# A change to a kernel

A Trainium2 kernel in raw Bass. Each change is traced through the code before it is run; then its result is given, and at the end why.

## The kernel

This version passes the check below. Parts that the changes do not touch are left out, as marked.

~~~python
import concourse.bass as bass
from concourse import mybir
from contextlib import ExitStack
B, D, HW = 16, 64, 256
HALF = B // 2
G = HALF
T = 2 * HW
HID, NODES, NE = 128, 64, 9
NODE = {"A": (0, 32), "B": (32, 48), "C": (48, 64)}
EDGES = [("A", "B"), ("B", "A"), ("A", "C"), ("C", "A"), ("B", "C"), ("C", "B"), ("A", "A"), ("B", "B"), ("C", "C")]
INNER, ST = 128, 16
BLK = INNER // ST
# ... lines 13 to 18 stand in the diff
EPS = 1e-5
R, _at = {}, 0
for _name, _n in (("b1", EXP * KC), ("bl", NE), ("b_in", 2), ("b_conv", 1), ("b_dt", 1),
                  ("b_out", 1), ("b2", EXP), ("cb2", 1), ("ln_g", EXP), ("ln_b", EXP)):
    R[_name] = _at
    _at += _n
# ... lines 25 to 38 stand in the diff
    return v.broadcast_to([*v.shape[:axis], n, *v.shape[axis + 1:]])
def build(nc, x, cW1, cb1, Wl, bl, Wr, Wf, bf, cW2, cb2, W_in, b_in, W_conv, b_conv, A_log, W_bc, b_bc,
# ... lines 41 to 44 left out
    AX = mybir.AxisListType.X
    dt_dram = nc.dram_tensor("dt_scratch", (2, BLK, NBLK, T), fp32, kind="Internal").ap()
    u_dram = nc.dram_tensor("u_scratch", (2, BLK, NBLK, T), fp32, kind="Internal").ap()
    ctx = ExitStack()
    with ctx:
        def sb(name, shape, dt=fp32):
            return ctx.enter_context(nc.sbuf_tensor(name, shape, dt))
        S = {n: ctx.enter_context(nc.semaphore(n)) for n in SEMS}
        def since(eng, name, count):
            if count <= 0:
                return
            eng.wait_ge(S[name], count)
        def so_far(g, ahead):
            return min(g + ahead, G)
# ... lines 59 to 69 left out
        ident = sb("ident", [128, 128])
# ... lines 71 to 73 left out
        gsel = sb("gsel", [128, NBLK])
        mask8 = sb("mask8", [128, BLK])
# ... lines 76 to 81 stand in the diff
        cols = sb("cols", [128, NROWS])
        bbc = sb("bbc", [2, ST])
        bbx = sb("bbx", [2, ST, BLK])
# ... lines 85 to 94 stand in the diff
        Aexp = sb("Aexp", [128, NBLK])
        Wbcs = sb("Wbcs", [128, 2 * ST])
        Wrep = sb("Wrep", [128, 2, ST, BLK])
        Wdts = sb("Wdts", [128, INNER])
        Wouts = sb("Wouts", [128, D])
        Wrt = sb("Wrt", [128, 2, EXP])
        brs = sb("brs", [128, EXP])
        W1H = sb("W1H", [128, EXP, FH], f32r)
        W1L = sb("W1L", [128, EXP, FH], f32r)
        W2s = sb("W2s", [128, EXP, KC, D])
# ... lines 105 to 112 stand in the diff
        rl = sb("rl", [128, T])
        u = rl
        dts = sb("dts", [128, 2, T])
# ... lines 116 to 122 stand in the diff
        sq2 = sb("sq2s", [128, HW])
        rs2 = sb("rs2s", [128, HW])
        rqs = sb("rqs", [128, HW])
        tns = sb("tns", [128, HW])
        xnt2 = sb("xnt2", [64, T])
# ... lines 128 to 133 stand in the diff
        hb = sb("hb", [128, 4, T])
        mes = sb("mes", [128, 4, HW])
# ... lines 136 to 150 left out
        Wrs_raw, at = within(buf0, 0, [NE, 2, HID])
        Wls, at = within(buf0, at, [NE, 2, HID])
        hT, at = within(buf0, at, [2, B, NODES])
        Wrsum, at = within(buf1, 0, [3, 2, HID])
        rT, at = within(buf1, at, [B, NODES])
        selWf, at = within(buf1[0:32], at, [EXP, 2, 64])
        Wfs, at = within(buf1, at, [HW])
        bfs, at = within(buf1, at, [HW])
        Wcv, at = within(buf1, at, [INNER])
        Asel, at = within(buf1, at, [ST, BLK])
        cb1s, at = within(buf1, at, [NODES])
        cW1bd, at = within(buf1, at, [2 * NODES])
        rows, at = within(buf1[0:NROWS], at, [128])
        assert at <= NBLK * T
        P = ctx.enter_context(nc.psum_tensor("P", [128, 8, 512], fp32))
        BB = 2
        XD, XA, XB, XC, YS = 3, 4, 5, 6, 7
        v = nc.vector
        a_ = nc.scalar
        pe = nc.tensor
        gp = nc.gpsimd
        def node_edges(t):
            return [i for i, (_, d) in enumerate(EDGES) if d == t]
        xv = x.rearrange("(h b) d l w -> h d b (l w)", h=2)
# ... lines 175 to 181 stand in the diff
            sp_.wait_ge(S["u"], g + 1)
            sp_.dma_start(u_dram[p].rearrange("e j t -> j e t"), u[:, :]).then_inc(S["u_out"], 16)
            if g == 0:
                sp_.wait_ge(S["res_ready"], 4)
            for c in range(CHUNKS):
# ... lines 187 to 193 stand in the diff
        def sp_out(sp_, g, p):
            sp_.wait_ge(S["acc"], EXP * (g + 1))
# ... lines 196 to 198 left out
        def _(sp_):
# ... lines 200 to 242 left out
            sp_out(sp_, G - 1, 1)
            sp_.wait_ge(S["out_sem"], 32 * G)
        def step_input(eng, by, g, p):
# ... lines 246 to 256 stand in the diff
            if n == 0:
                eng.wait_ge(S["cs"], g + 1)
            at = (SLOTS * g + n) % RING
            gp.tensor_tensor(hs[:, at, :, :], hs[:, at, :, :],
                             rep(Cs[:, p, :], 1, 2), ALU.mult).then_inc(S["cm"], 1)
        def pool_acc(eng, g, p, e):
# ... lines 263 to 265 left out
                prev = t1[:, p, :]
            else:
# ... lines 268 to 273 stand in the diff
            gp.memset(ident[:, :], 0.0).then_inc(S["k_zero"], 1)
            gp.memset(avg_m[:, :], 0.0).then_inc(S["k_zero"], 1)
            gp.memset(cW2bd[:, :], 0.0).then_inc(S["k_zero"], 1)
            gp.memset(Wrt[:, :, :], 0.0).then_inc(S["k_zero"], 1)
            gp.memset(pair_m[:, :], 0.5).then_inc(S["k_zero"], 1)
# ... lines 279 to 285 stand in the diff
            gp.affine_select(out=ident[:, :], in_=ident[:, :], compare_op=ALU.not_equal, fill=1.0, base=0,
                             pattern=[[-1, 128]], channel_multiplier=1).then_inc(S["k_ident"], 1)
# ... lines 288 to 297 left out
            gp.affine_select(out=gsel[:, :], in_=gsel[:, :], compare_op=ALU.is_ge, fill=0.0, base=BLK - 1,
                             pattern=[[BLK, NBLK]], channel_multiplier=-1).then_inc(S["k_sel"], 1)
            gp.affine_select(out=selWf[:, :, :, :], in_=selWf[:, :, :, :], compare_op=ALU.not_equal, fill=1.0, base=-EXP,
                             pattern=[[-1, EXP], [-2 * EXP, 2], [0, 64]], channel_multiplier=1).then_inc(S["k_sel"], 1)
# ... lines 302 to 311 stand in the diff
                gp.tensor_tensor(Wrsum[:, ti], Wrs_raw[:, e0], Wrs_raw[:, e1], ALU.add).then_inc(S["wrs_ready"], 1)
            eng.wait_ge(S["wrs_ready"], 3)
            for ti, t in enumerate("ABC"):
                gp.tensor_tensor(Wrsum[:, ti], Wrsum[:, ti], Wrs_raw[:, node_edges(t)[2]], ALU.add).then_inc(S["wrs_ready"], 1)
            eng.wait_ge(S["ld_ffn"], 32)
            eng.wait_ge(S["cols_ev"], 1)
            gp.tensor_tensor(W1g[:, :, :], W1r[:, :, :], rep(cols[:, R["ln_g"]:R["ln_g"] + EXP], 2, FH),
# ... lines 319 to 324 stand in the diff
                q = 1 - p
                def weighted(lo):
                    if prev is not None:
                        for e in range(lo, lo + 2):
                            pool_acc(eng, prev, q, e)
                pool_slot(eng, i, p, 0)
                if nxt is not None:
# ... lines 332 to 353 stand in the diff
            eng.wait_ge(S["cen1"], g + 1)
            since(eng, "var1", g)
# ... lines 356 to 362 stand in the diff
        def act_siluz(eng, g):
            eng.wait_ge(S["z_mm"], g + 1)
            since(eng, "c_rep_mm", g - 1)
# ... lines 366 to 376 left out
        def act_softplus(eng, g):
            eng.wait_ge(S["sp_abs"], g + 1)
            a_.activation(sp[:, :], sp[:, :], ACT.Exp, scale=-1.0).then_inc(S["sp_exp"], 1)
            eng.wait_ge(S["sp_exp"], g + 1)
            a_.activation(sp[:, :], sp[:, :], ACT.Ln, bias=onet[:, 0:1]).then_inc(S["sp_ln"], 1)
        def act_c(eng, g, p):
# ... lines 383 to 394 stand in the diff
            a_.activation(sq2[:, :], P[:, XB, 0:HW], ACT.Square).then_inc(S["sq2"], 1)
# ... lines 396 to 408 left out
        def act_wt(eng, g):
            eng.wait_ge(S["wtr"], 2 * (g + 1))
            since(eng, "wb_mm", EXP * g)
            a_.activation(wT[:, :], P[0:32, XD, 0:HW], ACT.Copy).then_inc(S["wtc"], 1)
        def act_wb(eng, g, r):
            eng.wait_ge(S["wb_mm"], EXP * g + 2 * r + 2)
            if r == 0:
                since(eng, "me", EXP * g)
            a_.activation(wbs[:, 2 * r:2 * r + 2, :].rearrange("p e f -> p (e f)"), P[:, YS, :], ACT.Copy).then_inc(S["wb"], 1)
# ... lines 418 to 423 left out
        def _(eng):
            for ap, src, sem in ((Wcv[:, :], W_conv, "ld_wssm"), (Als[:, :], A_log, "ld_wssm"), (Wins[0:64, :], W_in, "ld_wssm"),
                                 (Wins[64:128, :], W_in, "ld_wssm"), (Wbcs[:, :], W_bc, "ld_wssm"), (Wdts[:, :], W_dt, "ld_wssm"),
# ... lines 427 to 433 stand in the diff
            a_.activation(grs[:, :], gvar[:, :], ACT.Exp, scale=-0.5).then_inc(S["gn_rs"], 1)
            eng.wait_ge(S["prep1"], 4)
            eng.wait_ge(S["wmt_ev"], 2)
# ... lines 437 to 443 left out
            def body(i, p, nxt, nxt2, prev):
                q = 1 - p
                if nxt2 is not None:
                    act_lnA1(eng, nxt2)
# ... lines 448 to 485 stand in the diff
            act_siluz(eng, 0)
            act_silug(eng, 0)
            a_.preload_act_table_set("natural_log_exp_and_others")
# ... lines 489 to 493 left out
            a_.preload_act_table_set("silu_and_others")
            act_siluz(eng, 1)
            act_silug(eng, 1)
# ... lines 497 to 503 stand in the diff
            act_lnF2(eng, G - 1)
            act_router(eng, G - 1)
# ... lines 506 to 515 stand in the diff
            if n == 0:
                eng.wait_ge(S["b_mm"], g + 1)
            if n % 2 == 0:
                eng.wait_ge(S[f"u_in{c}"], 16 * (g + 1))
            since(eng, "scan", SLOTS * g + n)
# ... lines 521 to 544 stand in the diff
            since(eng, "u_out", 16 * g)
            v.tensor_scalar(rl[:, :], P[:, XA, :], bdt, 0.0, ALU.add, ALU.max).then_inc(S["sp_relu"], 1)
# ... lines 547 to 559 left out
        def dve_xn2(eng, g):
            eng.wait_ge(S["rq"], g + 1)
            since(eng, "xl2", g)
            for h in range(2):
                q = slice(64 * h, 64 * h + 64)
                v.tensor_tensor(xnt2[:, HW * h:HW * h + HW], P[q, XB, 0:HW], rqs[q, :], ALU.mult).then_inc(S["xn2"], 1)
            eng.wait_ge(S["xn2"], 2 * (g + 1))
            since(eng, "f1", EXP * KC * g)
            v.tensor_copy(X2[0:64, :], xnt2[:, :]).then_inc(S["xh2"], 1)
# ... lines 569 to 586 stand in the diff
            eng.wait_ge(S["ms1"], g + 1)
            v.tensor_tensor(rt[:, 4], rt[:, 3], bc(1), ALU.is_equal).then_inc(S["o1"], 1)
            eng.wait_ge(S["o1"], g + 1)
            v.scalar_tensor_tensor(out=rt[:, 5], in0=rt[:, 4], scalar=-2.0, in1=rt[:, 2], op0=ALU.mult, op1=ALU.add).then_inc(S["e2"], 1)
            eng.wait_ge(S["e2"], g + 1)
            v.tensor_reduce(rv[:, 2], rt[:, 5], AX, ALU.max).then_inc(S["m2"], 1)
            eng.wait_ge(S["m2"], g + 1)
            v.tensor_tensor(rt[:, 6], rt[:, 5], bc(2), ALU.is_equal).then_inc(S["s2"], 1)
            v.tensor_scalar(rv[:, 4], rv[:, 2], 1.0, None, ALU.add).then_inc(S["den"], 1)
            eng.wait_ge(S["s2"], g + 1)
            v.tensor_tensor(rt[:, 7], rt[:, 6], rank[:, :, :], ALU.mult).then_inc(S["s2r"], 1)
            eng.wait_ge(S["den"], g + 1)
            v.reciprocal(rv[:, 5], rv[:, 4]).then_inc(S["rden"], 1)
            eng.wait_ge(S["s2r"], g + 1)
# ... lines 601 to 619 stand in the diff
                eng.wait_ge(S["wb"], EXP // 2 * g + e // 2 + 1)
            since(eng, "acc", EXP * g + max(e - 3, 0))
            v.scalar_tensor_tensor(out=mes[:, e % 4, :], in0=P[:, (XC, XD)[e // 2 % 2], HW * (e % 2):HW * (e % 2) + HW],
# ... lines 623 to 625 left out
        def _(eng):
# ... lines 627 to 647 left out
            v.tensor_reduce(mask8[:, :], ident[:, :].rearrange("p (j e) -> p e j", e=BLK), AX, ALU.add).then_inc(S["k_mask"], 1)
            eng.wait_ge(S["ld_wssm"], 160)
            eng.wait_ge(S["k_mask"], 1)
            v.tensor_tensor(Asel[:, :, :], rep(Als[:, :], 2, BLK), rep(mask8[:, :], 1, ST), ALU.mult).then_inc(S["a_selx"], 1)
# ... lines 652 to 661 left out
            v.tensor_copy(bbx[:, :, :], rep(bbc[:, :], 2, BLK)).then_inc(S["bbx"], 1)
# ... lines 663 to 668 left out
            for ti, t in enumerate("ABC"):
                lo, hi = NODE[t]
                v.tensor_scalar(mu[:, ti], mu[:, ti], 1.0 / (hi - lo), None, ALU.mult).then_inc(S["mu_ready"], 1)
            eng.wait_ge(S["prep1"], 4)
            v.tensor_copy(bbcol[:, :], P[:, 7, 208:210]).then_inc(S["bbcol"], 1)
            v.tensor_copy(cols[:, :], P[:, 7, 0:NROWS]).then_inc(S["cols_ev"], 1)
            for h in range(2):
                v.tensor_copy(WmT2[:, h, :], P[:, 7, 128:192]).then_inc(S["wmt_ev"], 1)
            eng.wait_ge(S["cols_ev"], 1)
            for ti, t in enumerate("ABC"):
                e0, e1, e2 = (R["bl"] + i for i in node_edges(t))
                v.tensor_tensor(blsum[:, ti:ti + 1], cols[:, e0:e0 + 1], cols[:, e1:e1 + 1], ALU.add).then_inc(S["bls_ready"], 1)
            eng.wait_ge(S["bls_ready"], 3)
            for ti, t in enumerate("ABC"):
                e2 = R["bl"] + node_edges(t)[2]
# ... lines 684 to 696 stand in the diff
            for i in range(2):
                v.tensor_copy(Wrep[:, i], rep(Wbcs[:, ST * i:ST * i + ST], 2, BLK)).then_inc(S["wbr"], 1)
# ... lines 699 to 703 left out
            for ti, t in enumerate("ABC"):
                lo, hi = NODE[t]
                n = hi - lo
                bank, at = ((4, 0), (5, 0), (5, B * n))[ti]
# ... lines 708 to 711 left out
                v.tensor_copy(selS[:, k, BLK * k:BLK * k + BLK], mask8[:, :]).then_inc(S["k_selu"], 1)
            eng.wait_ge(S["k_sel"], 6)
            v.tensor_copy(selW[:, :, :], selWf[:, :, :, :].rearrange("p e h d -> p e (h d)")).then_inc(S["k_selw"], 1)
# ... lines 715 to 732 left out
            def body(i, p, nxt, nxt2, prev):
# ... lines 734 to 748 left out
                if nxt2 is not None:
# ... lines 750 to 775 stand in the diff
                body(i, i % 2, i + 1 if i + 1 < G else None, i + 2 if i + 2 < G else None, i - 1 if i > 0 else None)
            dve_gate(eng, G - 1)
# ... lines 778 to 782 left out
            for e in range(EXP):
                dve_expert(eng, G - 1, e)
        def pe_sum(eng, g, k):
# ... lines 786 to 791 stand in the diff
                last = pe.matmul(P[32 * q:32 * q + 32, YS, :], selS[:, k, :], hs[:, (SLOTS * g + n) % RING, q % 2, :],
                                 start=(k == 0), stop=(k == 3))
            last.then_inc(S["ysum"], 1)
        def pe_cenA(eng, g, bank=XD):
            since(eng, "me", EXP * (g - 3))
            pe.matmul(P[:, bank, 0:HW], cen_m[:, :], res[:, slice(g * HW, g * HW + HW)], start=True, stop=True).then_inc(S["cen1"], 1)
        def pe_varA(eng, g, bank=XD):
# ... lines 799 to 814 stand in the diff
        def pe_b(eng, g):
            eng.wait_ge(S["xc"], g + 1)
# ... lines 817 to 822 left out
        def pe_po(eng, g):
# ... lines 824 to 826 left out
            for h in range(2):
                last = pe.matmul(P[64 * h:64 * h + 64, XC, 0:HW], Wouts[:, :], ygs[:, HW * h:HW * h + HW], start=True, stop=True)
            last.then_inc(S["po"], 1)
        def pe_cenF(eng, g, p):
            eng.wait_ge(S["t1"], g + 1)
            since(eng, "gl", EXP * KC * g)
            pe.matmul(P[:, XB, 0:HW], cen_m[:, :], t1[:, p, :], start=True, stop=True).then_inc(S["cen2"], 1)
# ... lines 834 to 848 stand in the diff
        def pe_wb(eng, g, r):
            if r == 0:
                eng.wait_ge(S["wtc"], g + 1)
            else:
                eng.wait_ge(S["wb"], EXP // 2 * g + r)
            for e in (2 * r, 2 * r + 1):
                pe.matmul(P[:, YS, HW * (e % 2):HW * (e % 2) + HW], selW[:, e, :], wT[:, :],
                          start=True, stop=True).then_inc(S["wb_mm"], 1)
        def pe_f1(eng, g, r):
            e, k = r // KC, r % KC
# ... lines 859 to 866 stand in the diff
            pe.matmul(P[:, bank, :], W1H[:, e, 128 * k:128 * k + 128], X2[:, :], start=True, stop=False)
            pe.matmul(P[:, bank, :], W1L[:, e, 128 * k:128 * k + 128], X2[:, :], start=False, stop=True).then_inc(S["f1"], 1)
        def pe_f2(eng, g, r):
# ... lines 870 to 878 left out
            for h in range(2):
                last = pe.matmul(P[64 * h:64 * h + 64, (XC, XD)[pair % 2], HW * (e % 2):HW * (e % 2) + HW], W2s[:, e, k, :],
                                 hb[:, r % 4, HW * h:HW * h + HW], start=(k == 0), stop=(k == KC - 1))
            last.then_inc(S["f2"], 1)
        def pe_pair(eng, g, p):
            if p < EXP:
                pe_f1(eng, g, 2 * p)
                pe_f1(eng, g, 2 * p + 1)
            if p > 0:
                pe_f2(eng, g, 2 * p - 2)
# ... lines 889 to 895 stand in the diff
            eng.wait_ge(S["gn_agg"], HALF)
# ... lines 897 to 901 left out
            def features(fh):
                for b in range(HALF):
                    if fh == 0:
                        eng.wait_ge(S["gn_out"], b + 1)
                    last = pe.matmul(P[:, 2 * fh + b // 4, 128 * (b % 4):128 * (b % 4) + 128], gn[:, b, 128 * fh:128 * fh + 128],
# ... lines 907 to 935 left out
            for ti, t in enumerate("ABC"):
                todo = [(i, fh) for i in node_edges(t) for fh in range(2)]
                for n, (i, fh) in enumerate(todo):
                    last = pe.matmul(P[:, 6, B * ti:B * ti + B], Wls[:, i, fh, :], mu[:, "ABC".index(EDGES[i][0]), fh, :],
# ... lines 940 to 942 left out
            def outputs(c):
                eng.wait_ge(S["r_ready"], c // 2 + 1)
                for b in range(2 * c, 2 * c + 2):
                    for h in range(2):
                        last = pe.matmul(P[64 * h:64 * h + 64, c, HW * (b % 2):HW * (b % 2) + HW], rT[:, HALF * h + b, :], Wfs[:, :],
# ... lines 948 to 952 left out
            outputs(0)
# ... lines 954 to 966 stand in the diff
            mixed(3)
            pe_varA(eng, 0, XA)
# ... lines 969 to 978 left out
            for e in range(EXP):
                for k in range(KC):
                    last = pe.matmul(P[:, XB, KC * e + k:KC * e + k + 1], W1r[0:64, e, 128 * k:128 * k + 128],
# ... lines 982 to 984 left out
            pe_projg(eng, 1)
# ... lines 986 to 991 stand in the diff
                    pe_varA(eng, nxt2)
                if prev is not None:
                    pe_po(eng, prev)
                    pe_warm(eng, 2)
# ... lines 996 to 1035 stand in the diff
                    eng.wait_ge(S["k_selw"], 1)
                    eng.wait_ge(S["ld_dup"], 64)
# ... lines 1038 to 1042 left out
            pe_cenF(eng, G - 1, 1)
            pe_warm(eng, 4)
# ... lines 1045 to 1060 stand in the diff
        ('L1_attn_W_in', 'W_in'), ('L1_attn_b_in', 'b_in'), ('L1_attn_W_conv', 'W_conv'), ('L1_attn_b_conv', 'b_conv'),
        ('L1_attn_A_log', 'A_log'), ('L1_attn_W_bc', 'W_bc'), ('L1_attn_b_bc', 'b_bc'), ('L1_attn_W_dt', 'W_dt'),
# ... lines 1063 to 1080 left out
~~~

## The check

Each version is built for the chip and then run in the instruction-level simulator with its race detector on. The run must end, and the outputs must be finite and agree with the reference within bounds. A version can fail by a data race, a semaphore race, a deadlock, NaN or inf, wrong values, a read of memory that it has not written, or a refusal by the build. The simulator fills memory that was never written with NaN and refuses most reads of bytes that still belong to an earlier tile.

## Change 1, to the kernel above

~~~diff
--- before.py
+++ after.py
@@ -13,6 +13,8 @@
 NBLK = INNER // BLK
 SLOTS = NBLK // 2
 CHUNKS = 4
+BY_PE = (12, 13, 14, 15)
+EXP_ORDER = (0, 1, 2, 3, 4, 5, 6, 7, 8, 12, 9, 10, 13, 11, 14, 15)
 EXP, FH = 8, 256
 KC = FH // 128
 NROWS = EXP * KC + NE + 2 + 1 + 1 + 1 + EXP + 1 + EXP + EXP
@@ -25,14 +27,14 @@
 assert _at == NROWS
 SEMS = """ld_x0 ld_x1 ld_rows ld_wgn ld_wr ld_wl ld_wf ld_wssm ld_ffn ld_dup
 gn_stat gn_agg gn_avg gn_dev gn_dsq gn_var gn_ln gn_rs gn_out
-k_zero k_ident k_sel k_misc k_selu k_selw k_mask k_cw1 bbx bbcol
+k_zero k_ident k_sel k_misc k_selu k_seld k_selw k_mask k_cw1 bbx bbcol
 ht_mm ht_ev mu_ready wrs_ready o_mm c_mm bls_ready c_ev r_add r_ready out_mm out_ev y_mm res_ready
-prep1 cols_ev wmt_ev a_exp a_neg a_selx prep2 wz_hi wz_lo bz b1c wbr ffn_g ffn_h ffn_l
-cen1 sq1 var1 ln1 rs1 xn1 xh1 xl1 z_mm g_mm xc sg
-dtz_mm b_mm c_rep_mm sp_abs sp_exp sp_ln sp_relu cs dt u dt_out u_out dt_in0 dt_in1 dt_in2 dt_in3 u_in0 u_in1 u_in2 u_in3 col0 aexp
+prep1 cols_ev wmt_ev a_exp a_neg a_selx prep2 wz bz b1c wbr ffn_g ffn_h ffn_l
+cen1 sq1 var1 ln1 rs1 xn1 z_mm g_mm xc sg
+dtz_mm b_mm c_rep_mm sp_abs sp_exp sp_ln sp_relu cs dt u dt_out u_out dt_in0 dt_in1 dt_in2 dt_pe u_in0 u_in1 u_in2 u_in3 col0 aexp
 bm scan cm ysum
 yg po t1 cen2 sq2 var2 ln2 rs2 lnq rq tn xn2 xh2 xl2
-lg lgb m1 dd ex s1 ms1 o1 e2 m2 s2 s2r ms2 o2 den rden num wt vhi vlo wtr wtc wb_mm wb
+lg m1 dd ex s1 ms1 o1 e2 m2 s2 s2r ms2 o2 den rden num wt wn vhi vlo wtr wtc wb_mm wb
 f1 gl f2 me acc out_sem""".split()
 def rep(ap, axis, n):
     v = ap.unsqueeze(axis)
@@ -76,6 +78,7 @@
         selS = sb("selS", [128, 4, 32])
         selW = sb("selW", [32, EXP, 128], f32r)
         rank = sb("rank", [128, 4, EXP])
+        selD = sb("selD", [128, len(BY_PE), 128])
         epst = sb("epst", [128, 1])
         eps2t = sb("eps2t", [128, 1])
         onet = sb("onet", [128, 1])
@@ -85,10 +88,8 @@
         bbcol = sb("bbcol", [128, 2])
         Wins = sb("Wins", [128, 2 * INNER])
         WmT2 = sb("WmT2", [128, 2, 64])
-        WzH = sb("WzH", [128, 128], f32r)
-        WzL = sb("WzL", [128, 128], f32r)
-        WgH = sb("WgH", [128, 128], f32r)
-        WgL = sb("WgL", [128, 128], f32r)
+        Wzs = sb("Wzs", [128, 2, 128])
+        Wgs = sb("Wgs", [128, 2, 128])
         bz = sb("bz", [128, 1])
         Als = sb("Als", [128, ST])
         Aneg = sb("Aneg", [128, NBLK])
@@ -105,8 +106,7 @@
         b1c = sb("b1c", [128, EXP * KC])
         sq = sb("sq", [128, HW])
         rs = sb("rs", [128, HW])
-        xnt = sb("xnt", [64, T])
-        Xs = sb("Xs", [128, T], f32r)
+        xnt = sb("xnt", [128, HW])
         xc = sb("xc", [128, 2, T])
         sg = sb("sg", [128, 3, T])
         sp = sb("sp", [128, T])
@@ -116,7 +116,7 @@
         Cs = sb("Cs", [128, 2, T])
         av = sb("av", [128, NBLK, T])
         ub = sb("ub", [128, NBLK, T])
-        RING = 6
+        RING = 8
         hs = sb("hs", [128, RING, 2, T])
         ygs = sb("ygs", [128, T])
         t1 = sb("t1s", [128, 2, HW])
@@ -128,6 +128,7 @@
         X2 = sb("X2", [128, T], f32r)
         rt = sb("rt", [128, 12, 4, EXP])
         rv = sb("rv", [128, 8, 4])
+        ones_r = sb("ones_r", [1, 128])
         vv = sb("vv", [128, 2, 2, 2, EXP])
         wT = sb("wT", [32, HW], f32r)
         wbs = sb("wbs", [128, EXP, HW])
@@ -175,7 +176,7 @@
         ov = out.rearrange("(h b) d l w -> h d b (l w)", h=2)
         block = ctx.enter_context(nc.Block())
         def sp_spread(sp_, g, p):
-            since(sp_, "dt_in3", 16 * (g - 1))
+            since(sp_, "dt_in2", 16 * (g - 1))
             since(sp_, "u_in3", 16 * (g - 1))
             sp_.wait_ge(S["dt"], g + 1)
             sp_.dma_start(dt_dram[p].rearrange("e j t -> j e t"), dts[:, p, :]).then_inc(S["dt_out"], 16)
@@ -187,7 +188,8 @@
                 since(sp_, "scan", SLOTS * (g - 1) + 2 * c + 2)
                 if c == 0:
                     sp_.wait_ge(S["dt_out"], 16 * (g + 1))
-                sp_.dma_start(av[:, 4 * c:4 * c + 4, :], rep(dt_dram[p][:, 4 * c:4 * c + 4, :], 0, ST)).then_inc(S[f"dt_in{c}"], 16)
+                if 4 * c not in BY_PE:
+                    sp_.dma_start(av[:, 4 * c:4 * c + 4, :], rep(dt_dram[p][:, 4 * c:4 * c + 4, :], 0, ST)).then_inc(S[f"dt_in{c}"], 16)
                 if c == 0:
                     sp_.wait_ge(S["u_out"], 16 * (g + 1))
                 sp_.dma_start(ub[:, 4 * c:4 * c + 4, :], rep(u_dram[p][:, 4 * c:4 * c + 4, :], 0, ST)).then_inc(S[f"u_in{c}"], 16)
@@ -246,11 +248,13 @@
             eng.wait_ge(S["sp_ln"], g + 1)
             eng.wait_ge(S["sp_relu"], g + 1)
             since(eng, "dt_out", 16 * (g - 1))
+            since(eng, "dt_pe", len(BY_PE) * (g - 1))
             by.tensor_tensor(dts[:, p, :], rl[:, :], sp[:, :], ALU.add).then_inc(S["dt"], 1)
             eng.wait_ge(S["dt"], g + 1)
             by.tensor_tensor(u[:, :], dts[:, p, :], xc[:, p, :], ALU.mult).then_inc(S["u"], 1)
         def pool_restart(eng, g, c):
-            eng.wait_ge(S[f"dt_in{c}"], 16 * (g + 1))
+            if 4 * c not in BY_PE:
+                eng.wait_ge(S[f"dt_in{c}"], 16 * (g + 1))
             gp.memset(av[:, 4 * c:4 * c + 4, :].rearrange("p m (h f) -> p m h f", h=2)[:, :, :, 0:1], 0.0).then_inc(S["col0"], 1)
         def pool_slot(eng, g, p, n):
             eng.wait_ge(S["scan"], SLOTS * g + n + 1)
@@ -268,6 +272,20 @@
                 eng.wait_ge(S["acc"], EXP * g + e)
                 prev = acc[:, p, :]
             gp.tensor_tensor(acc[:, p, :], prev, mes[:, e % 4, :], ALU.add).then_inc(S["acc"], 1)
+        def pool_router(eng, g):
+            eng.wait_ge(S["o2"], g + 1)
+            gp.tensor_tensor(rt[:, 9], rt[:, 8], rep(rv[:, 2], 2, EXP), ALU.mult).then_inc(S["num"], 1)
+            eng.wait_ge(S["num"], g + 1)
+            gp.tensor_tensor(rt[:, 10], rt[:, 9], rt[:, 4], ALU.add).then_inc(S["wt"], 1)
+            eng.wait_ge(S["wt"], g + 1)
+            eng.wait_ge(S["rden"], g + 1)
+            gp.tensor_tensor(rt[:, 11], rt[:, 10], rep(rv[:, 5], 2, EXP), ALU.mult).then_inc(S["wn"], 1)
+            eng.wait_ge(S["wn"], g + 1)
+            w4 = rt[:, 11].rearrange("p (q h) e -> p q h e", h=2)
+            since(eng, "wtr", 2 * g)
+            gp.tensor_copy(vv[:, :, :, 0, :].bitcast(f32r), w4).then_inc(S["vhi"], 1)
+            eng.wait_ge(S["vhi"], g + 1)
+            gp.tensor_tensor(vv[:, :, :, 1, :], w4, vv[:, :, :, 0, :], ALU.subtract).then_inc(S["vlo"], 1)
         @block.gpsimd
         def _(eng):
             gp.memset(cW1bd[:, :], 0.0).then_inc(S["k_cw1"], 1)
@@ -279,7 +297,9 @@
             gp.memset(gsel[:, :], 1.0).then_inc(S["k_zero"], 1)
             gp.memset(selWf[:, :, :, :], 0.0).then_inc(S["k_zero"], 1)
             gp.memset(selS[:, :, :], 0.0).then_inc(S["k_zero"], 1)
-            eng.wait_ge(S["k_zero"], 8)
+            gp.memset(Wzs[:, :, :], 0.0).then_inc(S["k_zero"], 1)
+            gp.memset(Wgs[:, :, :], 0.0).then_inc(S["k_zero"], 1)
+            eng.wait_ge(S["k_zero"], 10)
             for h in range(2):
                 gp.memset(avg_m[64 * h:64 * h + 64, 64 * h:64 * h + 64], 1.0 / D).then_inc(S["k_misc"], 1)
             eng.wait_ge(S["k_misc"], 2)
@@ -302,10 +322,14 @@
             gp.memset(epst[:, :], EPS).then_inc(S["k_misc"], 1)
             gp.memset(eps2t[:, :], EPS * EPS).then_inc(S["k_misc"], 1)
             gp.memset(onet[:, :], 1.0).then_inc(S["k_misc"], 1)
+            gp.memset(ones_r[:, :], 1.0).then_inc(S["k_misc"], 1)
             for e in range(EXP):
                 gp.memset(rank[:, :, e:e + 1], float(EXP - e)).then_inc(S["k_misc"], 1)
             eng.wait_ge(S["k_ident"], 1)
             gp.tensor_tensor(cen_m[:, :], ident[:, :], avg_m[:, :], ALU.subtract).then_inc(S["k_misc"], 1)
+            for k, m in enumerate(BY_PE):
+                gp.tensor_copy(selD[:, k, :].rearrange("p (s e) -> p s e", e=BLK),
+                               rep(ident[:, BLK * m:BLK * m + BLK], 1, ST)).then_inc(S["k_seld"], 1)
             eng.wait_ge(S["ld_wr"], 32)
             for ti, t in enumerate("ABC"):
                 e0, e1, e2 = node_edges(t)
@@ -319,6 +343,8 @@
                              ALU.mult).then_inc(S["ffn_g"], 1)
             eng.wait_ge(S["ffn_h"], 1)
             gp.tensor_tensor(W1L[:, :, :], W1g[:, :, :], W1H[:, :, :], ALU.subtract).then_inc(S["ffn_l"], 1)
+            eng.wait_ge(S["res_ready"], 4)
+            pool_restart(eng, 0, 3)
             for c in range(2):
                 pool_restart(eng, 0, c)
             def body(i, p, nxt, nxt2, prev):
@@ -332,22 +358,27 @@
                     step_input(eng, gp, nxt, q)
                 pool_restart(eng, i, 2)
                 pool_slot(eng, i, p, 1)
+                if prev is not None:
+                    pool_router(eng, prev)
                 pool_slot(eng, i, p, 2)
-                pool_restart(eng, i, 3)
                 pool_slot(eng, i, p, 3)
+                pool_slot(eng, i, p, 4)
                 weighted(0)
-                pool_slot(eng, i, p, 4)
+                pool_slot(eng, i, p, 5)
                 weighted(2)
-                pool_slot(eng, i, p, 5)
+                pool_slot(eng, i, p, 6)
+                if nxt is not None and i > 0:
+                    pool_restart(eng, nxt, 0)
+                    pool_restart(eng, nxt, 1)
                 weighted(4)
-                pool_slot(eng, i, p, 6)
                 pool_slot(eng, i, p, 7)
-                if nxt is not None:
+                if nxt is not None and i == 0:
                     pool_restart(eng, nxt, 0)
                     pool_restart(eng, nxt, 1)
                 weighted(6)
             for i in range(G):
                 body(i, i % 2, i + 1 if i + 1 < G else None, i + 2 if i + 2 < G else None, i - 1 if i > 0 else None)
+            pool_router(eng, G - 1)
             for e in range(EXP):
                 pool_acc(eng, G - 1, 1, e)
         def act_lnA1(eng, g, bank=XD):
@@ -356,7 +387,7 @@
             a_.activation(sq[:, :], P[:, bank, 0:HW], ACT.Square).then_inc(S["sq1"], 1)
         def act_lnA2(eng, g, bank=XD):
             eng.wait_ge(S["var1"], g + 1)
-            since(eng, "xn1", 2 * g)
+            since(eng, "xn1", g)
             a_.activation(rs[:, :], P[:, bank, HW:T], ACT.Ln, bias=epst[:, 0:1]).then_inc(S["ln1"], 1)
             eng.wait_ge(S["ln1"], g + 1)
             a_.activation(rs[:, :], rs[:, :], ACT.Exp, scale=-0.5).then_inc(S["rs1"], 1)
@@ -383,12 +414,18 @@
             eng.wait_ge(S["c_rep_mm"], g + 1)
             since(eng, "cm", SLOTS * (g - 1))
             a_.activation(Cs[:, p, :], P[:, XC, :], ACT.Identity, bias=bbcol[:, 1:2]).then_inc(S["cs"], 1)
-        def act_decay(eng, g, lo, hi):
-            for m in range(lo, hi):
-                if m % 4 == 0:
-                    eng.wait_ge(S[f"dt_in{m // 4}"], 16 * (g + 1))
+        def act_decay(eng, g, *blocks):
+            for m in blocks:
                 steps = av[:, m, :].rearrange("p (h f) -> p h f", h=2)[:, :, 1:HW]
-                a_.activation(steps, steps, ACT.Exp, scale=Aneg[:, m:m + 1]).then_inc(S["aexp"], 1)
+                if m in BY_PE:
+                    eng.wait_ge(S["dt_pe"], len(BY_PE) * g + BY_PE.index(m) + 1)
+                    since(eng, "scan", SLOTS * (g - 1) + m // 2 + 1)
+                    dt_of = P[:, YS if m == 14 else XA, :].rearrange("p (h f) -> p h f", h=2)[:, :, 1:HW]
+                else:
+                    if m % 4 == 0:
+                        eng.wait_ge(S[f"dt_in{m // 4}"], 16 * (g + 1))
+                    dt_of = steps
+                a_.activation(steps, dt_of, ACT.Exp, scale=Aneg[:, m:m + 1]).then_inc(S["aexp"], 1)
         def act_lnF1(eng, g):
             eng.wait_ge(S["cen2"], g + 1)
             since(eng, "var2", g)
@@ -427,7 +464,7 @@
                                  *((Wouts[32 * q:32 * q + 32, :], W_out.rearrange("(c q e) n -> q c e n", c=4, q=4)[q], "ld_wssm") for q in range(4))):
                 eng.dma_start(ap, src).then_inc(S[sem], 16)
             a_.preload_act_table_set("natural_log_exp_and_others")
-            eng.wait_ge(S["k_misc"], 4)
+            eng.wait_ge(S["k_misc"], 5)
             eng.wait_ge(S["gn_var"], 1)
             a_.activation(gvar[:, :], P[:, 0, 2 * HALF:3 * HALF], ACT.Ln, bias=epst[:, 0:1]).then_inc(S["gn_ln"], 1)
             eng.wait_ge(S["gn_ln"], 1)
@@ -448,38 +485,38 @@
                 act_decay(eng, i, 4, 5)
                 if nxt2 is not None:
                     act_lnA2(eng, nxt2)
-                act_decay(eng, i, 5, 6)
+                act_decay(eng, i, 6, 7)
                 if prev is not None:
                     act_lnF1(eng, prev)
-                act_decay(eng, i, 6, 7)
+                act_decay(eng, i, 8, 12)
                 if prev is not None:
                     act_lnF2(eng, prev)
                 if nxt is not None:
                     act_c(eng, nxt, q)
+                act_decay(eng, i, 9, 10, 13)
                 if prev is not None:
                     act_router(eng, prev)
-                act_decay(eng, i, 7, 11)
-                if prev is not None:
-                    act_wt(eng, prev)
-                act_decay(eng, i, 11, NBLK)
+                act_decay(eng, i, 11, 14, 15)
                 if prev is not None:
                     a_.preload_act_table_set("gelu_and_others")
                     for n in range(EXP):
                         act_gelu(eng, prev, n)
-                        if n < EXP // 2:
-                            act_wb(eng, prev, n)
+                        if n == 1:
+                            act_wt(eng, prev)
+                        if n in range(2, 6):
+                            act_wb(eng, prev, n - 2)
                 if nxt2 is not None:
                     a_.preload_act_table_set("silu_and_others")
                     act_siluz(eng, nxt2)
                     act_silug(eng, nxt2)
                 a_.preload_act_table_set("natural_log_exp_and_others")
                 if nxt is not None:
-                    act_decay(eng, nxt, 0, 2)
+                    act_decay(eng, nxt, 0, 1)
                 if nxt2 is not None:
                     act_abs(eng, nxt2)
                     act_softplus(eng, nxt2)
                 if nxt is not None:
-                    act_decay(eng, nxt, 2, 4)
+                    act_decay(eng, nxt, 2, 3)
             act_lnA1(eng, 0, XA)
             act_lnA2(eng, 0, XA)
             a_.preload_act_table_set("silu_and_others")
@@ -497,7 +534,7 @@
             a_.preload_act_table_set("natural_log_exp_and_others")
             act_abs(eng, 1)
             act_softplus(eng, 1)
-            act_decay(eng, 0, 0, 4)
+            act_decay(eng, 0, 0, 1, 2, 3)
             for i in range(G):
                 body(i, i % 2, i + 1 if i + 1 < G else None, i + 2 if i + 2 < G else None, i - 1 if i > 0 else None)
             act_lnF1(eng, G - 1)
@@ -506,10 +543,10 @@
             a_.preload_act_table_set("gelu_and_others")
             for n in range(EXP):
                 act_gelu(eng, G - 1, n)
-                if n == 0:
+                if n == 1:
                     act_wt(eng, G - 1)
-                if n < EXP // 2:
-                    act_wb(eng, G - 1, n)
+                if n in range(2, 6):
+                    act_wb(eng, G - 1, n - 2)
         ring = P[:, 0:2, :]
         def dve_slot(eng, g, n):
             c = n // 2
@@ -521,24 +558,16 @@
             v.scalar_tensor_tensor(out=ring, in0=rep(P[:, BB, :], 1, 2), scalar=bbcol[:, 0:1], in1=ub[:, 2 * n:2 * n + 2, :],
                                    op0=ALU.add, op1=ALU.mult).then_inc(S["bm"], 1)
             eng.wait_ge(S["bm"], SLOTS * g + n + 1)
-            eng.wait_ge(S["aexp"], NBLK * g + 2 * n + 2)
+            eng.wait_ge(S["aexp"], NBLK * g + max(EXP_ORDER.index(2 * n), EXP_ORDER.index(2 * n + 1)) + 1)
             if n % 2 == 0:
-                eng.wait_ge(S["col0"], CHUNKS * g + c + 1)
+                eng.wait_ge(S["col0"], 1 if 2 * n in BY_PE else (CHUNKS - 1) * g + c + 2)
             since(eng, "ysum", 4 * g + n // 2 + 1 - RING // 2)
             v.tensor_tensor_scan(hs[:, (SLOTS * g + n) % RING].rearrange("p a t -> p (a t)"), av[:, 2 * n:2 * n + 2, :].rearrange("p a t -> p (a t)"),
                                  ring.rearrange("p a t -> p (a t)"), 0.0, ALU.mult, ALU.add).then_inc(S["scan"], 1)
         def dve_xn(eng, g, bank=XD):
             eng.wait_ge(S["rs1"], g + 1)
-            since(eng, "xl1", g)
-            for h in range(2):
-                q = slice(64 * h, 64 * h + 64)
-                v.tensor_tensor(xnt[:, HW * h:HW * h + HW], P[q, bank, 0:HW], rs[q, :], ALU.mult).then_inc(S["xn1"], 1)
-        def dve_xsplit(eng, g):
-            eng.wait_ge(S["xn1"], 2 * (g + 1))
             since(eng, "g_mm", g)
-            v.tensor_copy(Xs[0:64, :], xnt[:, :]).then_inc(S["xh1"], 1)
-            eng.wait_ge(S["xh1"], g + 1)
-            v.tensor_tensor(Xs[64:128, :], xnt[:, :], Xs[0:64, :], ALU.subtract).then_inc(S["xl1"], 1)
+            v.tensor_tensor(xnt[:, :], P[:, bank, 0:HW], rs[:, :], ALU.mult).then_inc(S["xn1"], 1)
         def dve_relu(eng, g):
             bdt = cols[:, R["b_dt"]:R["b_dt"] + 1]
             eng.wait_ge(S["sp_abs"], g + 1)
@@ -569,18 +598,16 @@
             eng.wait_ge(S["xh2"], g + 1)
             v.tensor_tensor(X2[64:128, :], xnt2[:, :], X2[0:64, :], ALU.subtract).then_inc(S["xl2"], 1)
         def dve_router1(eng, g):
+            logits = P[:, YS, 0:4 * EXP].rearrange("p (c e) -> p c e", e=EXP)
             eng.wait_ge(S["lg"], 2 * (g + 1))
-            since(eng, "dd", g)
-            v.tensor_tensor(rt[:, 0], P[:, XB, HW:HW + 4 * EXP].rearrange("p (c e) -> p c e", e=EXP),
-                            rep(brs[:, :], 1, 4), ALU.add).then_inc(S["lgb"], 1)
-            eng.wait_ge(S["lgb"], g + 1)
-            v.tensor_reduce(rv[:, 0], rt[:, 0], AX, ALU.max).then_inc(S["m1"], 1)
+            v.tensor_reduce(rv[:, 0], logits, AX, ALU.max).then_inc(S["m1"], 1)
             eng.wait_ge(S["m1"], g + 1)
             since(eng, "ex", g)
-            v.tensor_tensor(rt[:, 1], rt[:, 0], rep(rv[:, 0], 2, EXP), ALU.subtract).then_inc(S["dd"], 1)
+            v.tensor_tensor(rt[:, 1], logits, rep(rv[:, 0], 2, EXP), ALU.subtract).then_inc(S["dd"], 1)
         def dve_router2(eng, g):
             bc = lambda k: rep(rv[:, k], 2, EXP)
             eng.wait_ge(S["ex"], g + 1)
+            since(eng, "wn", g)
             v.scalar_tensor_tensor(out=rt[:, 3], in0=rt[:, 2], scalar=1.0, in1=rank[:, :, :], op0=ALU.is_ge, op1=ALU.mult).then_inc(S["s1"], 1)
             eng.wait_ge(S["s1"], g + 1)
             v.tensor_reduce(rv[:, 1], rt[:, 3], AX, ALU.max).then_inc(S["ms1"], 1)
@@ -601,19 +628,6 @@
             v.tensor_reduce(rv[:, 3], rt[:, 7], AX, ALU.max).then_inc(S["ms2"], 1)
             eng.wait_ge(S["ms2"], g + 1)
             v.tensor_tensor(rt[:, 8], rt[:, 7], bc(3), ALU.is_equal).then_inc(S["o2"], 1)
-            eng.wait_ge(S["o2"], g + 1)
-            v.tensor_tensor(rt[:, 9], rt[:, 8], bc(2), ALU.mult).then_inc(S["num"], 1)
-            eng.wait_ge(S["num"], g + 1)
-            v.tensor_tensor(rt[:, 10], rt[:, 9], rt[:, 4], ALU.add).then_inc(S["wt"], 1)
-            eng.wait_ge(S["wt"], g + 1)
-            eng.wait_ge(S["rden"], g + 1)
-            v.tensor_tensor(rt[:, 11], rt[:, 10], bc(5), ALU.mult).then_inc(S["vhi"], 1)
-            eng.wait_ge(S["vhi"], 2 * g + 1)
-            w4 = rt[:, 11].rearrange("p (q h) e -> p q h e", h=2)
-            since(eng, "wtr", 2 * g)
-            v.tensor_copy(vv[:, :, :, 0, :].bitcast(f32r), w4).then_inc(S["vhi"], 1)
-            eng.wait_ge(S["vhi"], 2 * g + 2)
-            v.tensor_tensor(vv[:, :, :, 1, :], w4, vv[:, :, :, 0, :], ALU.subtract).then_inc(S["vlo"], 1)
         def dve_expert(eng, g, e):
             if e % 2 == 0:
                 eng.wait_ge(S["f2"], EXP * KC * g + 2 * KC * (e // 2 + 1))
@@ -684,13 +698,12 @@
                 v.tensor_tensor(blsum[:, ti:ti + 1], blsum[:, ti:ti + 1], cols[:, e2:e2 + 1], ALU.add).then_inc(S["bls_ready"], 1)
             eng.wait_ge(S["bls_ready"], 6)
             eng.wait_ge(S["prep2"], 2)
-            v.tensor_copy(WzH[:, :], P[:, 7, 0:128]).then_inc(S["wz_hi"], 1)
-            by_sum = lambda w: w.rearrange("p (q c e) -> p q c e", q=4, c=4)
-            by_block = lambda w: w.rearrange("p (c q e) -> p q c e", c=4, q=4)
-            v.tensor_copy(by_sum(WgH[:, :]), by_block(Wins[:, INNER:2 * INNER])).then_inc(S["wz_hi"], 1)
-            eng.wait_ge(S["wz_hi"], 2)
-            v.tensor_tensor(WzL[:, :], P[:, 7, 0:128], WzH[:, :], ALU.subtract).then_inc(S["wz_lo"], 1)
-            v.tensor_tensor(by_sum(WgL[:, :]), by_block(Wins[:, INNER:2 * INNER]), by_sum(WgH[:, :]), ALU.subtract).then_inc(S["wz_lo"], 1)
+            eng.wait_ge(S["k_zero"], 10)
+            for h in range(2):
+                q = slice(64 * h, 64 * h + 64)
+                v.tensor_copy(Wzs[q, h, :], P[q, 7, 0:128]).then_inc(S["wz"], 1)
+                v.tensor_copy(Wgs[q, h, :].rearrange("p (q c e) -> p q c e", q=4, c=4),
+                              Wins[q, INNER:2 * INNER].rearrange("p (c q e) -> p q c e", c=4, q=4)).then_inc(S["wz"], 1)
             v.tensor_tensor(bz[:, :], P[:, 7, 128:129], cols[:, R["b_conv"]:R["b_conv"] + 1], ALU.add).then_inc(S["bz"], 1)
             eng.wait_ge(S["a_exp"], 1)
             v.tensor_scalar(Aneg[:, :], Aexp[:, :], -1.0, None, ALU.mult).then_inc(S["a_neg"], 1)
@@ -750,26 +763,23 @@
                     dve_xn(eng, nxt2)
                 if prev is not None:
                     dve_router1(eng, prev)
+                    dve_xn2(eng, prev)
+                if prev is not None:
                     dve_router2(eng, prev)
-                    dve_xn2(eng, prev)
-                if nxt2 is not None:
-                    dve_xsplit(eng, nxt2)
                 dve_slot(eng, i, 2)
                 dve_slot(eng, i, 3)
+                dve_slot(eng, i, 4)
                 experts(0)
-                dve_slot(eng, i, 4)
+                dve_slot(eng, i, 5)
                 experts(2)
-                dve_slot(eng, i, 5)
+                dve_slot(eng, i, 6)
                 experts(4)
-                dve_slot(eng, i, 6)
                 dve_slot(eng, i, 7)
                 experts(6)
             dve_xn(eng, 0, XA)
-            dve_xsplit(eng, 0)
             dve_relu(eng, 0)
             step_input(eng, v, 0, 0)
             dve_xn(eng, 1)
-            dve_xsplit(eng, 1)
             eng.wait_ge(S["prep2"], 3)
             v.tensor_tensor(b1c[:, :], P[:, XB, 0:EXP * KC], cols[:, R["b1"]:R["b1"] + EXP * KC], ALU.add).then_inc(S["b1c"], 1)
             for i in range(G):
@@ -786,6 +796,7 @@
             eng.wait_ge(S["cm"], SLOTS * g + 2 * k + 2)
             if k == 0:
                 since(eng, "yg", g)
+                eng.wait_ge(S["aexp"], NBLK * g + EXP_ORDER.index(14) + 1)
                 since(eng, "wb", EXP // 2 * min(g, G - 1))
             for q in range(4):
                 n = 2 * k + q // 2
@@ -799,16 +810,19 @@
             eng.wait_ge(S["sq1"], g + 1)
             pe.matmul(P[:, bank, HW:T], avg_m[:, :], sq[:, :], start=True, stop=True).then_inc(S["var1"], 1)
         def pe_projz(eng, g):
-            eng.wait_ge(S["xl1"], g + 1)
+            eng.wait_ge(S["xn1"], g + 1)
             since(eng, "sp_relu", g)
+            since(eng, "aexp", NBLK * (g - 1))
             since(eng, "gl", EXP * KC * (g - 2) - 1)
-            pe.matmul(P[:, XA, :], WzH[:, :], Xs[:, :], start=True, stop=False)
-            pe.matmul(P[:, XA, :], WzL[:, :], Xs[:, :], start=False, stop=True).then_inc(S["z_mm"], 1)
+            for h in range(2):
+                last = pe.matmul(P[:, XA, HW * h:HW * h + HW], Wzs[:, h, :], xnt[:, :], start=True, stop=True)
+            last.then_inc(S["z_mm"], 1)
         def pe_projg(eng, g):
             since(eng, "cs", g)
             since(eng, "me", EXP * (g - 2) - 2)
-            pe.matmul(P[:, XC, :], WgH[:, :], Xs[:, :], start=True, stop=False)
-            pe.matmul(P[:, XC, :], WgL[:, :], Xs[:, :], start=False, stop=True).then_inc(S["g_mm"], 1)
+            for h in range(2):
+                last = pe.matmul(P[:, XC, HW * h:HW * h + HW], Wgs[:, h, :], xnt[:, :], start=True, stop=True)
+            last.then_inc(S["g_mm"], 1)
         def pe_dtz(eng, g):
             eng.wait_ge(S["xc"], g + 1)
             pe.matmul(P[:, XA, :], Wdts[:, :], xc[:, g % 2, :], start=True, stop=True).then_inc(S["dtz_mm"], 1)
@@ -834,15 +848,25 @@
         def pe_varF(eng, g):
             eng.wait_ge(S["sq2"], g + 1)
             pe.matmul(P[:, XB, HW:T], avg_m[:, :], sq2[:, :], start=True, stop=True).then_inc(S["var2"], 1)
+        def pe_spread(eng, g, m):
+            eng.wait_ge(S["dt"], g + 1)
+            if m == BY_PE[0]:
+                eng.wait_ge(S["sp_relu"], so_far(g, 2))
+            elif m == 14:
+                since(eng, "dd", g)
+            else:
+                eng.wait_ge(S["aexp"], NBLK * g + EXP_ORDER.index(m - 1 if m == 13 else m - 2) + 1)
+            pe.matmul(P[:, YS if m == 14 else XA, :], selD[:, m - BY_PE[0], :], dts[:, g % 2, :],
+                      start=True, stop=True).then_inc(S["dt_pe"], 1)
         def pe_router(eng, g):
             eng.wait_ge(S["tn"], g + 1)
-            eng.wait_ge(S["lnq"], g + 1)
             for q in range(2):
-                pe.matmul(P[:, XB, HW + 2 * EXP * q:HW + 2 * EXP * q + 2 * EXP], tns[:, 128 * q:128 * q + 128],
-                          Wrt[:, :, :].rearrange("p h e -> p (h e)"), start=True, stop=True).then_inc(S["lg"], 1)
+                at = P[:, YS, 2 * EXP * q:2 * EXP * q + 2 * EXP]
+                pe.matmul(at, tns[:, 128 * q:128 * q + 128], Wrt[:, :, :].rearrange("p h e -> p (h e)"), start=True, stop=False)
+                pe.matmul(at, ones_r[:, :], rep(brs[0:1, :], 1, 2), start=False, stop=True).then_inc(S["lg"], 1)
         def pe_wt(eng, g):
             eng.wait_ge(S["vlo"], g + 1)
-            eng.wait_ge(S["xn1"], 2 * so_far(g, 4))
+            eng.wait_ge(S["xn1"], so_far(g, 4))
             since(eng, "me", EXP * g)
             for q in range(2):
                 pe.transpose(P[0:32, XD, 128 * q:128 * q + 128], vv[:, q].rearrange("p h r e -> p (h r e)"), ident[:, :]).then_inc(S["wtr"], 1)
@@ -859,8 +883,7 @@
             if r == 0:
                 eng.wait_ge(S["xl2"], g + 1)
                 eng.wait_ge(S["sp_relu"], so_far(g, 2))
-            if r == 1:
-                eng.wait_ge(S["lgb"], g + 1)
+                eng.wait_ge(S["aexp"], NBLK * so_far(g, 2))
             if r >= 2:
                 eng.wait_ge(S["gl"], EXP * KC * g + r - 1)
             bank = (XA, XB)[r % 2]
@@ -889,7 +912,7 @@
                 pe_f2(eng, g, 2 * p - 1)
         def pe_warm(eng, n, bank=YS):
             for _ in range(n):
-                pe.matmul(P[:, bank, :], WzH[:, :], W1H[:, 0:2, :].rearrange("p e f -> p (e f)"), start=True, stop=True)
+                pe.matmul(P[:, bank, :], W1H[:, 0, 0:128], W1H[:, 0:2, :].rearrange("p e f -> p (e f)"), start=True, stop=True)
         @block.tensor
         def _(eng):
             eng.wait_ge(S["k_sel"], 6)
@@ -954,13 +977,13 @@
             outputs(1)
             eng.wait_ge(S["c_ev"], 3)
             eng.wait_ge(S["r_add"], 3)
-            eng.wait_ge(S["wz_lo"], 2)
+            eng.wait_ge(S["wz"], 4)
             eng.wait_ge(S["bz"], 1)
             mixed(0)
             outputs(2)
             mixed(1)
             outputs(3)
-            eng.wait_ge(S["k_misc"], 14)
+            eng.wait_ge(S["k_misc"], 15)
             eng.wait_ge(S["res_ready"], 1)
             pe_cenA(eng, 0, XA)
             mixed(2)
@@ -986,6 +1009,7 @@
             pe_dtz(eng, 1)
             pe_cenA(eng, 2)
             eng.wait_ge(S["k_selu"], 4)
+            eng.wait_ge(S["k_seld"], len(BY_PE))
             def body(i, p, nxt, nxt2, prev):
                 q = 1 - p
                 if nxt2 is not None:
@@ -996,40 +1020,43 @@
                     pe_cenF(eng, prev, q)
                 if nxt is not None:
                     pe_c(eng, nxt)
-                if prev is not None:
-                    pe_warm(eng, 2)
+                pe_spread(eng, i, 12)
+                if prev is not None:
                     pe_varF(eng, prev)
+                    pe_warm(eng, 4)
+                    pe_router(eng, prev)
+                pe_spread(eng, i, 13)
+                if prev is not None:
+                    eng.wait_ge(S["dd"], prev + 1)
+                    pe_warm(eng, 4)
+                pe_spread(eng, i, 14)
+                pe_spread(eng, i, 15)
+                if prev is not None:
+                    pe_pair(eng, prev, 0)
                     pe_warm(eng, 6)
-                    pe_router(eng, prev)
-                    pe_warm(eng, 12)
+                    pe_pair(eng, prev, 1)
                     pe_wt(eng, prev)
-                    pe_warm(eng, 6)
-                    pe_pair(eng, prev, 0)
-                    pe_warm(eng, 8)
-                    pe_wb(eng, prev, 0)
-                    for n in range(1, 4):
+                    for n in range(2, 6):
                         pe_pair(eng, prev, n)
-                        pe_wb(eng, prev, n)
-                    pe_pair(eng, prev, 4)
-                pe_sum(eng, i, 0)
-                pe_sum(eng, i, 1)
-                if prev is not None:
-                    for n in range(5, 8):
+                        pe_wb(eng, prev, n - 2)
+                    for n in range(6, 8):
                         pe_pair(eng, prev, n)
-                pe_sum(eng, i, 2)
                 if nxt2 is not None:
                     pe_projz(eng, nxt2)
                     pe_projg(eng, nxt2)
                 if prev is not None:
                     pe_pair(eng, prev, 8)
+                pe_sum(eng, i, 0)
+                pe_sum(eng, i, 1)
                 if nxt2 is not None:
                     pe_dtz(eng, nxt2)
                 if nxt is not None:
                     pe_b(eng, nxt)
+                pe_sum(eng, i, 2)
                 if i + 3 < G:
                     pe_cenA(eng, i + 3)
                 if prev is not None:
-                    pe_warm(eng, 8, XB)
+                    pe_warm(eng, 4, XB)
                 pe_sum(eng, i, 3)
             for i in range(G):
                 if i == 1:
@@ -1045,16 +1072,16 @@
             pe_varF(eng, G - 1)
             pe_warm(eng, 6)
             pe_router(eng, G - 1)
+            eng.wait_ge(S["dd"], G)
             pe_warm(eng, 8)
             pe_pair(eng, G - 1, 0)
-            pe_warm(eng, 8)
+            pe_warm(eng, 4)
+            pe_pair(eng, G - 1, 1)
             pe_wt(eng, G - 1)
-            pe_warm(eng, 2)
-            pe_wb(eng, G - 1, 0)
-            for n in range(1, 4):
+            for n in range(2, 6):
                 pe_pair(eng, G - 1, n)
-                pe_wb(eng, G - 1, n)
-            for n in range(4, 9):
+                pe_wb(eng, G - 1, n - 2)
+            for n in range(6, 9):
                 pe_pair(eng, G - 1, n)
 _INS = [('x', 'x'), ('L0_conv_W1', 'cW1'), ('L0_conv_b1', 'cb1'), ('L0_conv_Wl', 'Wl'), ('L0_conv_bl', 'bl'),
         ('L0_conv_Wr', 'Wr'), ('L0_conv_Wf', 'Wf'), ('L0_conv_bf', 'bf'), ('L0_conv_W2', 'cW2'), ('L0_conv_b2', 'cb2'),
~~~

### Trace

1. Hunks in order.
- Constants: `BY_PE`, `EXP_ORDER`. SEMS drops `wz_hi wz_lo xh1 xl1 dt_in3 lgb`, adds `k_seld wz dt_pe wn`.
- Buffers: `selD`, `Wzs`, `Wgs`, `ones_r` added. `xnt` becomes [128,256], `Xs` goes, `RING` is 8.
- SP skips the dt load of chunk 3.
- Pool: `pool_router`, more memsets, `selD`, one restart of chunk 3, new slot order.
- ACT: decay takes block lists and reads PSUM for 12-15; `act_wt`/`act_wb` move.
- DVE: no `Xs` split, no bias add, router tail gone, slots reordered.
- PE: `pe_spread` into XA/YS, logits into YS, zero-padded fp32 projections, sums after the pairs.

2. Does the ACT order match `EXP_ORDER`? The prologue gives 0,1,2,3. The body gives `(4, 5)`, `(6, 7)`, `(8, 12)`, `(9, 10, 13)`, `(11, 14, 15)`, then 0,1,2,3 of the next g. This is the list exactly. The star argument makes `4, 5` two blocks, no longer a range. Slot counts: n=4 needs 11, n=5 needs 14, n=6 needs 13, n=7 needs 16. Each covers both blocks.

3. Does `selD` give the right rows? `selD[:, k, s*8+e]` is `ident[:, 8m+e]`, so output partition 8s+e holds `dts[8m+e]`. The replaced DMA writes `dts` as (j e), reads it as (s, e, m), and gives the same row. `k_seld` reaches 4 and PE waits for 4. Pool builds it after `k_ident`.

4. Column zero of chunk 3: the DMA no longer overwrites it, and ACT writes `[:, :, 1:HW]` only, so one memset lasts. `col0` runs 1 (chunk 3), then 2,3,4 for g=0 and 5,6,7 for g=1. The wait `(CHUNKS - 1) * g + c + 2` gives 2,3,4 and 5,6,7. For n=6 it is 1. The memset follows `res_ready` 4, so setup data is gone. Decay 12 at g=0 comes after decay 4, whose `dt_in1` load also followed `res_ready` 4. For later g, `scan` at `8(g-1)+m//2+1` closes the overwrite.

5. XA. Spread 12 waits `sp_relu` i+2 (or G), so dtz(i+1) has been read. Earlier gelu reads are behind `pe_projz`'s `gl` wait; in the last body no projz precedes, and whether `pe_f2` waits for its gelu is in left-out lines, though f2 consumes `hb` from every gelu. Spread 13 waits index 9, count 10 (block 12); spread 15 waits count 13 (block 13). `pe_f1` r=0 waits `aexp` 16(i+1), and projz(i+2) waits 16(i+1), so both follow exp 15.

6. YS. Could `pe_warm` overwrite block 14 before ACT reads it? The warm after spread 14 stands after `pe_pair(0)`, whose f1 waits for all 16 exps. At i=0 `pe_sum` k=0 waits for index of 14. Logits are protected by `eng.wait_ge(S["dd"], prev + 1)` before the next YS warm, and spread 14 has `since(eng, "dd", g)`. Old `wb` reads are behind the k=0 wait of the preceding sum. No YS write stands between sums 0 and 3: dtz, b, cenA and the XB warm use other banks. Closed.

7. Router matmul: the K=128 product with `start=True, stop=False`, then K=1 with `ones_r[1,128]` and `rep(brs[0:1, :], 1, 2)` of [1,2,8], giving 16 columns. The q=1 group starts after q=0 has ended, and the Trainium skill's PSUM page says `first_mm` clears bits, not data. So columns 0:16 survive. `k_misc` 15 covers `ones_r`. `brs` was formerly read by DVE. PE waits `ld_dup` 64 near the first router, but which loads that counts is left out. DVE reads one PSUM tensor per instruction, which is legal.

8. Does ACT deadlock with PE? PE runs spread 12, varF, router, spread 13, `dd`, spread 14 and 15. ACT runs lnF1, exp 12, lnF2, c, exp 13, `act_router`, exp 14 and 15. varF needs sq2, issued before exp 12; lnF2 needs varF, after spread 12. Router needs `tn`, whose writer is left out; DVE's next piece is `dve_router1`, and nothing printed ties `tn` to exp 13. `dd` needs only DVE after `lg`; the exp that DVE then awaits follows exp 13, whose spread needs exp 12. No cycle is seen.

9. Pool router: `num`, `wt`, `wn`, `vhi`, `vlo` each once per g, with waits g+1 between them. `wn` waits `rden`. DVE reuses `rt[:, 4]` and `rv[:, 2]` only after `since(eng, "wn", g)`, count g for the previous pass. `vv` is guarded by `wtr` 2g. All operands are SBUF, so GpSimd's lack of PSUM access does not matter.

10. Feed-forward order. `pe_wt` writes XD after pair 1, whose f2(0), f2(1) go to XC. The first XD f2 is in pair 3, after `pe_wb(0)` has waited `wtc`. `pe_wt` waits `xn1` min(g+4, G): g=0 in body 1 gives xn(3), the one just placed in XD. ACT does wt after gelu 1 and wb 0-3 after gelu 2-5, while PE does wb 0-3 after pairs 2-5. `projg` waits `me` 8i-2, six experts, and pairs up to 7 precede it. Closed.

11. `hs` ring: 8g+n reuses 8(g-1)+n. The wait is 4g+n//2-3, exactly that sum's completion in the previous body. Late sums of body i are therefore not needed by slots of i. Pool trip i=3: slot 6, restart(4,0) and (4,1), which need scan 8i+4, already made; weighted(4). DVE's me(4..7) need acc 1..4, supplied by weighted(0) and (2). The earlier restart already preceded weighted(6), so an SP order that held all eight accs first could not have run before either.

12. Projections: `Wzs` and `Wgs` are zeroed (`k_zero` 10), then only half h is copied; `wz` reaches 4. Column half h receives only rows of half h. `Wzs[q, h]` uses both halves of bank 7, which formerly multiplied the hi and lo copies by the same weights. `xnt` reuse waits `g_mm` g, after both matmuls of g-1. `k_misc` counts 2+4+8+1=15; ACT's 5 covers epst, eps2t, onet.

13. Space per partition: hs +8192, selD +2048, ones_r +512, xnt -1024, Xs -2048, weights 0; net +7680 bytes. The total cannot be formed because many allocations are left out. Names removed from SEMS show no remaining printed use.

14. Weighing: no printed line races, starves or miscounts. The riskiest new access is the YS spread of block 14, closed by f1's `aexp` wait at `NBLK * so_far(g, 2)` before the next YS warm. The remaining doubt is the hidden `brs` load wait and the space total. A pass is forecast.

Verdict before the run: it passes the check (chance of passing: 77 in 100).

### Result

The version passed the check. It also gave the right result on a Trainium2 chip.

## Why change 1 passed

A near version failed with a data race:

~~~text
PsumBankConflict: PSUM bank conflict (core 0): PE WRITE(P) and the earlier PE WRITE(P) both use PSUM bank 4, partitions 0-31, and nothing orders them: the earlier instruction is PE instruction #71 and engine PE is only synchronized with PE instructions through #70. PSUM collision: two Tensor Engine matmuls from different row tiles (stationary operands at SBUF partitions 0 and 64, tiling mode 64x128) write the same PSUM bank quadrant (partitions 0-127 and 0-127) without ordering. The PE array runs different row tiles of one tiling mode concurrently; on trn2 this is NRT error 1004 (PSUM_COLLISION) at 4 or more fp32 columns per matmul and silently wrong sums at 1-2 columns.
[cut]
~~~

From that version to this one (the hunks that bear on the fault; 5 others are left out):

~~~diff
--- before.py
+++ after.py
@@ -89,6 +89,6 @@
         Wins = sb("Wins", [128, 2 * INNER])
         WmT2 = sb("WmT2", [128, 2, 64])
-        Wzs = sb("Wzs", [128, 128])
-        Wgs = sb("Wgs", [128, 128])
+        Wzs = sb("Wzs", [128, 2, 128])
+        Wgs = sb("Wgs", [128, 2, 128])
         bz = sb("bz", [128, 1])
         Als = sb("Als", [128, ST])
@@ -301,5 +298,7 @@
             gp.memset(selWf[:, :, :, :], 0.0).then_inc(S["k_zero"], 1)
             gp.memset(selS[:, :, :], 0.0).then_inc(S["k_zero"], 1)
-            eng.wait_ge(S["k_zero"], 8)
+            gp.memset(Wzs[:, :, :], 0.0).then_inc(S["k_zero"], 1)
+            gp.memset(Wgs[:, :, :], 0.0).then_inc(S["k_zero"], 1)
+            eng.wait_ge(S["k_zero"], 10)
             for h in range(2):
                 gp.memset(avg_m[64 * h:64 * h + 64, 64 * h:64 * h + 64], 1.0 / D).then_inc(S["k_misc"], 1)
@@ -700,7 +699,10 @@
             eng.wait_ge(S["bls_ready"], 6)
             eng.wait_ge(S["prep2"], 2)
-            v.tensor_copy(Wzs[:, :], P[:, 7, 0:128]).then_inc(S["wz"], 1)
-            v.tensor_copy(Wgs[:, :].rearrange("p (q c e) -> p q c e", q=4, c=4),
-                          Wins[:, INNER:2 * INNER].rearrange("p (c q e) -> p q c e", c=4, q=4)).then_inc(S["wz"], 1)
+            eng.wait_ge(S["k_zero"], 10)
+            for h in range(2):
+                q = slice(64 * h, 64 * h + 64)
+                v.tensor_copy(Wzs[q, h, :], P[q, 7, 0:128]).then_inc(S["wz"], 1)
+                v.tensor_copy(Wgs[q, h, :].rearrange("p (q c e) -> p q c e", q=4, c=4),
+                              Wins[q, INNER:2 * INNER].rearrange("p (c q e) -> p q c e", c=4, q=4)).then_inc(S["wz"], 1)
             v.tensor_tensor(bz[:, :], P[:, 7, 128:129], cols[:, R["b_conv"]:R["b_conv"] + 1], ALU.add).then_inc(S["bz"], 1)
             eng.wait_ge(S["a_exp"], 1)
@@ -810,7 +813,8 @@
             eng.wait_ge(S["xn1"], g + 1)
             since(eng, "sp_relu", g)
+            since(eng, "aexp", NBLK * (g - 1))
             since(eng, "gl", EXP * KC * (g - 2) - 1)
             for h in range(2):
-                last = pe.matmul(P[:, XA, HW * h:HW * h + HW], Wzs[64 * h:64 * h + 64, :], xnt[64 * h:64 * h + 64, :], start=True, stop=True)
+                last = pe.matmul(P[:, XA, HW * h:HW * h + HW], Wzs[:, h, :], xnt[:, :], start=True, stop=True)
             last.then_inc(S["z_mm"], 1)
         def pe_projg(eng, g):
@@ -818,5 +822,5 @@
             since(eng, "me", EXP * (g - 2) - 2)
             for h in range(2):
-                last = pe.matmul(P[:, XC, HW * h:HW * h + HW], Wgs[64 * h:64 * h + 64, :], xnt[64 * h:64 * h + 64, :], start=True, stop=True)
+                last = pe.matmul(P[:, XC, HW * h:HW * h + HW], Wgs[:, h, :], xnt[:, :], start=True, stop=True)
             last.then_inc(S["g_mm"], 1)
         def pe_dtz(eng, g):
@@ -974,5 +978,5 @@
             eng.wait_ge(S["c_ev"], 3)
             eng.wait_ge(S["r_add"], 3)
-            eng.wait_ge(S["wz"], 2)
+            eng.wait_ge(S["wz"], 4)
             eng.wait_ge(S["bz"], 1)
             mixed(0)
~~~

The likeliest place to break is the pair of projection matmuls in `pe_projz` and `pe_projg`. In each, two matmuls, one per column half `HW * h`, write one PSUM bank back to back with no wait between them.

The near version sliced both operands to 64 partitions: `Wzs[64 * h:64 * h + 64, :], xnt[64 * h:64 * h + 64, :]`. Its stationary operands therefore began at partitions 0 and 64, two row tiles. The message reports two PE writes to bank 4, mode 64x128, unordered. `XA` is 4, and of the two pairs that the repair rewrites only that of `pe_projz` writes it. `pe_projg` had the same form on `XC`, bank 6; the printed part of the message does not name it.

Disjoint columns do not help. The Trainium skill's PSUM page says different row tiles may not access one bank at the same time, and the message says the array runs them concurrently.

This version contracts over all 128 partitions with `Wzs[:, h, :], xnt[:, :]`, so both matmuls use one full row tile. The sums stay right because Pool zeroes `Wzs` and `Wgs`, DVE waits `k_zero` 10 and copies only half h into slab h, and PE waits `eng.wait_ge(S["wz"], 4)`.

The trace in hindsight. The forecast was right. Step 12 came nearest: it showed the zeroed slabs, the four `wz` copies and the `xnt` reuse wait. It treated the padding as a matter of values and never asked about row tiles, and step 14 ranked the block 14 spread in `YS` as riskiest. The recounts hold: slots 11, 14, 13, 16; `k_misc` 15; +7680 bytes. 

The pass settles the space total, and no fault over the `brs` load was reported. Step 5's `pe_f2` wait, step 7's `ld_dup` meaning and step 8's `tn` writer rested on left-out lines. Step 6 did not treat the `yg` read before the new `YS` warms.

To carry over. When a projection is split into two unordered matmuls of one tiling mode that write the same PSUM bank quadrant, check the start partitions of the stationary operands: halves at 0 and 64 are different row tiles and collide even at disjoint columns, while zero-padding to all 128 partitions avoids it.
